# A change to a kernel

A Trainium2 kernel in raw Bass. Each change is traced through the code before it is run; then its result is given, and at the end why.

## The inputs

From the reference program:

~~~python
kernel_name = 'mk_decoder_postln_d1_seqx_r4_2cb7d6'
~~~

The reference program's inputs, by name, type and shape:

~~~text
x: float32 [2, 512, 512]
ctx_2048: float32 [2, 1024, 512]
L0_attn_wq_codes: float32 [512, 2048]
L0_attn_wq_scales: float32 [16, 2048]
L0_attn_bq: float32 [2048]
L0_attn_wk_codes: float32 [512, 2048]
L0_attn_wk_scales: float32 [16, 2048]
L0_attn_bk: float32 [2048]
L0_attn_wv_codes: float32 [512, 2048]
L0_attn_wv_scales: float32 [16, 2048]
L0_attn_bv: float32 [2048]
L0_attn_wo_codes: float32 [2048, 512]
L0_attn_wo_scales: float32 [64, 512]
L0_attn_bo: float32 [512]
L0_xattn_W_qkv: float32 [1536, 512]
L0_xattn_W_o: float32 [512, 512]
L0_xattn_beta_q: float32 []
L0_xattn_beta_k: float32 []
L0_xattn_gate: float32 []
L0_xattn_log_tau: float32 []
L0_ffn_w_gate_up: float32 [4096, 512]
L0_ffn_w_down: float32 [512, 2048]
~~~

## The kernel

This version passes the check below. Parts that the changes do not touch are left out, as marked.

~~~python
from contextlib import ExitStack
import concourse.bass as bass
from concourse import mybir
F32 = mybir.dt.float32
F32R = mybir.dt.float32r
BF16 = mybir.dt.bfloat16
I32 = mybir.dt.int32
ALU = mybir.AluOpType
ACT = mybir.ActivationFunctionType
AX = mybir.AxisListType.X
NB, S, D = 2, 512, 512
NH, HD = 16, 128
SC = float(HD) ** -0.5
NK = 1024
TOPK = 54
NM = 16
WARM = 11
EPS = 1e-5
class Queue:
    def __init__(self, sem):
        self.sem = sem
        self.items = []
        self.n = 0
    def add(self, fn, waits, inc):
        if inc:
            self.n += 1
        self.items.append((waits, fn, inc))
        return (self.sem, self.n)
    def emit(self, eng):
        reached = {}
        for waits, fn, inc in self.items:
            for sem, v in waits:
                if reached.get(id(sem), 0) < v:
                    reached[id(sem)] = v
                    eng.wait_ge(sem, v)
            if fn is None:
                continue
            ins = fn(eng)
            if inc:
                ins.then_inc(self.sem, 1)
def flat(ws):
    out = []
    for w in ws:
        if w is None:
            continue
        if isinstance(w, list):
            out += flat(w)
        else:
            out.append(w)
    return out
def decoder_layer(nc, xT, xn, wq, sq, wk, sk, wv, sv, wo, so, bqk, bv, bo,
                  xwq, xwo, ctxT, ctxn, scal, wg, wu, wd, rq, rk, out):
    with ExitStack() as top:
        def sem(name):
            return top.enter_context(nc.semaphore(name))
        pe, act, dve, pool = (Queue(sem(n)) for n in ("s_pe", "s_act", "s_dve", "s_pool"))
        sp = Queue(None)
        def op(q, fn, *waits):
            return q.add(fn, flat(waits), True)
        class Slot:
            def __init__(self, name):
                self.sem = sem(name)
                self.n = 0
            def load(self, dst, src, *waits, q=sp):
                self.n += 1
                s = self.sem
                q.add(lambda e: e.dma_start(dst, src).then_inc(s, 16), flat(waits), False)
                return (s, 16 * self.n)
        def mm(outp, pairs, *waits, start=True, stop=True, count=True, at={}):
            ws = flat(waits)
            k = len(pairs)
            for i, (a, b) in enumerate(pairs):
                st, sp_ = start and i == 0, stop and i == k - 1
                last = count and i == k - 1
                def f(e, a=a, b=b, st=st, sp_=sp_):
                    return e.matmul(outp, a, b, start=st, stop=sp_)
                tok = pe.add(f, (ws if i == 0 else []) + flat(at.get(i, [])), last)
            return tok
        regs = {}
        def mm_if(outp, pairs, extra, reg, flag, t_flag, *waits, at={}):
            pe.add(lambda e: e.load(regs[reg], flag), flat([t_flag]), False) if t_flag else None
            mm(outp, pairs[:-1], *waits, stop=False, count=False, at=at)
            def f(e):
                with e.If_ne(regs[reg], 0):
                    for a, b in extra:
                        e.matmul(outp, a, b, start=False, stop=False)
            pe.add(f, [], False)
            return mm(outp, pairs[-1:], at.get(len(pairs) - 1), start=False)
        def two(ah, al, bh):
            return [(al, bh), (ah, bh)]
        def three(ah, al, bh, bl):
            return [(al, bh), (ah, bh), (ah, bl)]
        P = [top.enter_context(nc.psum_tensor(f"p{i}", [128, 512], F32)) for i in range(8)]
        def sbt(ctx, name, shape, dt=F32):
            return ctx.enter_context(nc.sbuf_tensor(name, shape, dt))
# ... lines 96 to 118 left out
        JA = sbt(top, "JA", [128, 512], BF16)
# ... lines 120 to 128 left out
        WV = sbt(top, "WV", [128, 2, 4, 512], F32R)
        V = sbt(top, "V", [128, 2, 2, 4, 512], F32R)
        XT = R1[:, 0:8192].rearrange("p (b x k c) -> p b x k c", b=2, x=2, k=4)
        WQK = R1[:, 8192:12288].rearrange("p (s w x k c) -> p s w x k c", s=2, w=2, x=2, k=4)
        RAW = sbt(top, "RAW", [128, 4, 512])
        SCL = sbt(top, "SCL", [128, 4, 512])
        SX0 = sbt(top, "SX0", [128, 1024])
        ph1 = ExitStack()
        QK = sbt(ph1, "QK", [128, 2, 2, 2, 512], F32R)
        PT = sbt(ph1, "PT", [128, 2, 4, 512], F32R)
        OT = sbt(ph1, "OT", [128, 4, 2, 512], F32R)
        WO = sbt(ph1, "WO", [128, 2, 2, 2, 512], F32R)
        PR = sbt(ph1, "PR", [128, 3, 512])
        BO = sbt(ph1, "BO", [128, 512])
        JK = sbt(ph1, "JK", [128, 512], BF16)
        ph1.close()
        ph2 = ExitStack()
        C1 = sbt(ph2, "C1", [128, 8192], F32R)
        SX = sbt(ph2, "SX", [128, 7, 1024])
        SG = sbt(ph2, "SG", [128, 2, 512])
        CN = sbt(ph2, "CN", [128, 2, 2, 512], F32R)
        ph2.close()
        raw_s = [Slot(f"s_raw{i}") for i in range(4)]
        scl_s = [Slot(f"s_scl{i}") for i in range(4)]
        misc_s = Slot("s_misc")
        acc_s = [Slot(f"s_acc{b}") for b in range(2)]
# ... lines 155 to 162 left out
        W = {}
        pend = []
        NJ = 32
        HB = [(2 * p + i, b) for p in range(6) for b in range(2) for i in range(2)]
        HB += [(12 + i, b) for b in range(2) for i in range(4)]
        WJ = []
        for j, (h, b) in enumerate(HB):
            WJ.append(WJ[j - 2] if j >= 2 and HB[j - 2][0] == h else j)
        AVEND = {(h // 4, b): j for j, (h, b) in enumerate(HB)}
        now = [-1]
        checks, sums = [], []
        FL = {}
        def check_lo(key, lo, tl):
            checks.append((now[0], key, lo, tl))
        def run_checks():
            for _ in range(2):
                if not checks or checks[0][0] >= now[0]:
                    return
                _, key, lo, tl = checks.pop(0)
                n, col, ts = FL.setdefault(key, (4 if key[0] == "v" else 2, len(FL), []))
                m = mag[:, col % 8, len(ts):len(ts) + 1]
                T[("JA",)] = op(act, lambda e, lo=lo, m=m: e.activation(JA[:, :], lo, ACT.Abs, accum_out=m),
                                tl, T.get(("JA",)), T.get(("flag", col - 8)))
                ts.append(T[("JA",)])
                if len(ts) == n:
                    sums.append((now[0], key))
        def run_sums():
            while sums and sums[0][0] < now[0]:
                _, key = sums.pop(0)
                n, col, ts = FL[key]
                k, ps = fbank()
                o = ps[0:1, 0:n]
                t = pe.add(lambda e, o=o, col=col, n=n: e.matmul(o, ones[:, 0:1], mag[:, col % 8, 0:n],
                                                                 start=True, stop=True),
                           flat([ts, t_one, bank[5 + k]]), True)
                t = op(act, lambda e, o=o, col=col, n=n: e.activation(fsum[:, 0:n], o, ACT.Copy,
                                                                       accum_out=flag[:, col:col + 1]),
                       t, T.get(("flag", col - 1)))
                bank[5 + k] = T[("flag", col)] = t
        def flag_of(key):
            c = FL[key][1]
            return flag[0:1, c:c + 1].bitcast(I32), T[("flag", c)]
        def piece_a(key, hi, lo, src, ssrc, sview, free, em, el, ready=None, pre=None):
            n = npiece[0]
# ... lines 207 to 210 left out
            else:
                td = raw_s[k].load(RAW[:, k, :], src, raw_free[k])
                ts = scl_s[k].load(SCL[:, k, 0:sview], ssrc, raw_free[k], ready)
                scl = SCL[:, k, :]
            raw = RAW[:, k, :]
            if sview == 128:
                rv = raw.rearrange("p (a c) -> p a c", a=4)
                sv_ = scl[:, 0:128].unsqueeze(1).to_broadcast((128, 4, 128))
            else:
                rv, sv_ = raw, scl
            tm = op(em, lambda e: e.tensor_tensor(rv, rv, sv_, ALU.mult), td, ts)
            th = op(act, lambda e: e.activation(hi, raw, ACT.Copy), tm, free)
            def b():
                tl = op(el, lambda e: e.tensor_tensor(lo, raw, hi, ALU.subtract), th, free)
                raw_free[k] = tl
                W.setdefault(key, []).extend([th, tl])
                if key[:2] not in (("qk", 0), ("qk", 1)):
                    check_lo(key[:2], lo, tl)
            pend.append(b)
        def flush():
            while pend:
                pend.pop(0)()
        def prep_qk(j, w, em=None, el=None, pre=None):
            h, s = HB[j][0], j % 2
            src, ss = ((wq, rq if h > 1 else sq), (wk, rk if h > 1 else sk))[w]
            hi = WQK[:, s, w, 0].rearrange("p a c -> p (a c)")
            lo = WQK[:, s, w, 1].rearrange("p a c -> p (a c)")
            piece_a(("qk", j, w), hi, lo, src[h], bc8(ss, h), 128, T.get(("proj", j - 2, w)),
                    em or pool, el or pool, T[("scr", w)] if h > 1 else None, pre)
        def bc8(ss, h):
            return ss[:, h * 128:(h + 1) * 128].unsqueeze(1).to_broadcast((16, 8, 128))
        def prep_v(g, kt, em=None, el=None):
            ssrc = sv[:, g * 512:(g + 1) * 512].unsqueeze(1).to_broadcast((16, 8, 512))
            piece_a(("v", g), WV[:, 0, kt], WV[:, 1, kt], wv[g, kt], ssrc, 512,
                    T.get(("vproj", g - 1, 1)), em or pool, el or dve)
        def prep_o(h):
            s, i = (h // 2) % 2, h % 2
            ssrc = so[4 * h:4 * h + 4, :].unsqueeze(1).to_broadcast((4, 32, 512))
            piece_a(("o", h // 2), WO[:, s, i, 0], WO[:, s, i, 1], wo[h], ssrc, 512,
                    T.get(("woproj", h // 2 - 2, 1)), pool, pool)
        T = {}
        bank = [None] * 8
        nf = [0]
        def fbank():
            k = nf[0] % 3
            nf[0] += 1
            return k, P[5 + k][:, :]
        evac = []
        def proj_qk(j, w):
            b, s = HB[j][1], j % 2
            k, ps = fbank()
            pairs, extra = [], []
            for kt in range(4):
                wh, wl, xh, xl = WQK[:, s, w, 0, kt], WQK[:, s, w, 1, kt], XT[:, b, 0, kt], XT[:, b, 1, kt]
                pairs += [(wh, xh), (wh, xl)]
                extra.append((wl, xh))
            if HB[j][0] < 2:
                t = mm(ps, pairs + extra, W[("qk", WJ[j], w)], T[("xt", b)], bank[5 + k])
            else:
                f, t_f = flag_of(("qk", WJ[j]))
                t = mm_if(ps, pairs, extra, "qk", f, None if w else t_f, W[("qk", WJ[j], w)], T[("xt", b)], bank[5 + k])
            evac_qk(j, w, k, ps, t)
        def proj_first():
            (kq, pq), (kk, pk) = fbank(), fbank()
            def part(w, ps, kt):
                return mm(ps, [(WQK[:, 0, w, 0, kt], XT[:, 0, 0, kt]), (WQK[:, 0, w, 1, kt], XT[:, 0, 0, kt]),
                               (WQK[:, 0, w, 0, kt], XT[:, 0, 1, kt])], W[("qk", 0, w)][0], T[("xt", 0)][2 * kt],
                          start=kt == 0, stop=kt == 3, at={1: [W[("qk", 0, w)][1]], 2: [T[("xt", 0)][2 * kt + 1]]})
            part(0, pq, 0)
            part(0, pq, 1)
            part(1, pk, 0)
            part(0, pq, 2)
            part(1, pk, 1)
            evac_qk(0, 0, kq, pq, part(0, pq, 3))
            part(1, pk, 2)
            evac_qk(0, 1, kk, pk, part(1, pk, 3))
        def evac_qk(j, w, k, ps, t):
            h, s = HB[j][0], j % 2
            T[("proj", j, w)] = t
            bias = (bqs if h > 1 else bqk_t)[:, w * 16 + h:w * 16 + h + 1]
            hi, lo = QK[:, s, w, 0], QK[:, s, w, 1]
            free = T.get(("S", 4 * (j - 2) + 3))
            th = op(act, lambda e: e.activation(hi, ps, ACT.Identity, bias=bias), t, free, T_BQK, T.get(("bqs",)) if h > 1 else None)
            def lo_():
                tl = op(dve, lambda e: e.scalar_tensor_tensor(
                    out=lo, in0=ps, scalar=bias, in1=hi, op0=ALU.add, op1=ALU.subtract), th, free, T_BQK)
                bank[5 + k] = [th, tl]
                T[("qk", j, w)] = [th, tl]
            evac.append(lo_)
        def proj_v(G, b, tt):
            k, ps = fbank()
            pairs, extra = [], []
            for kt in range(4):
                c = slice(tt * 128, (tt + 1) * 128)
                xh, xl = XT[:, b, 0, kt, c], XT[:, b, 1, kt, c]
                pairs += two(xh, xl, WV[:, 0, kt])
                extra.append((xh, WV[:, 1, kt]))
            f, t_f = flag_of(("v", G))
            t = mm_if(ps, pairs, extra, "v", f, None if tt else t_f, T[("xt", b)], W[("v", G)], bank[5 + k])
            evac_v(G, b, tt, k, ps, t)
        def evac_v(G, b, tt, k, ps, t):
            if tt == 3:
                T[("vproj", G, b)] = t
            hi, lo = V[:, b, 0, tt], V[:, b, 1, tt]
            free = T[("AV", AVEND[G - 1, b])] if G else None
            th = op(act, lambda e: e.activation(hi, ps, ACT.Copy), t, free)
            def lo_():
                tl = op(dve, lambda e: e.tensor_tensor(lo, ps, hi, ALU.subtract), th, free)
                bank[5 + k] = [th, tl]
                T.setdefault(("v", G, b), []).extend([th, tl])
            evac.append(lo_)
        v_first = []
        def proj_v_first(kt):
            if kt == 0:
                v_first.extend([(-1, P[4][:, :])] + [fbank() for _ in range(3)])
            for tt, (k, ps) in enumerate(v_first):
                c = slice(tt * 128, (tt + 1) * 128)
                xh, xl = XT[:, 0, 0, kt, c], XT[:, 0, 1, kt, c]
                t = mm(ps, [(xh, WV[:, 0, kt]), (xl, WV[:, 0, kt]), (xh, WV[:, 1, kt])], T[("xt", 0)],
                       W[("v", 0)][2 * kt], bank[5 + k] if kt == 0 else None, start=kt == 0, stop=kt == 3,
                       at={2: [W[("v", 0)][2 * kt + 1]]})
                if kt == 3:
                    evac_v(0, 0, tt, k, ps, t)
# ... lines 334 to 349 left out
            def add_():
                r = b * 4 + tt
                ta = op(dve, lambda e: e.tensor_tensor(a, ps, a, ALU.add), t, T[("acc", r)])
                bank[5 + k] = ta
                T[("acc", r)] = ta
            evac.append(add_)
        def scores(i):
            j, qt = divmod(i, 4)
            s = j % 2
            c = slice(qt * 128, (qt + 1) * 128)
            ps = P[i % 2][:, :]
            T[("S", i)] = mm(ps, three(QK[:, s, 0, 0, c], QK[:, s, 0, 1, c], QK[:, s, 1, 0], QK[:, s, 1, 1]),
                             T[("qk", j, 0)], T[("qk", j, 1)], T.get(("exp", i - 2)))
            m = nms[:, i % 4:i % 4 + 1]
            nsc = ssc[:, 1:2] if HB[j][0] > 1 else -SC
            tm = op(dve, lambda e: e.tensor_scalar(JK[:, :], ps, nsc, None, ALU.mult, ALU.min, accum_out=m),
                    T[("S", i)], T.get(("max", i - 1)), T.get(("exp", i - 4)))
            T[("max", i)] = tm
        def softexp(i):
            ps = P[i % 2][:, :]
            sc = ssc[:, 0:1] if HB[i // 4][0] > 1 else SC
            m = nms[:, i % 4:i % 4 + 1]
            T[("exp", i)] = op(act, lambda e: e.activation(
                PR[:, i % 3, :], ps, ACT.Exp, bias=m, scale=sc, accum_out=rs[:, i % 4:i % 4 + 1]),
                T[("max", i)], T.get(("T", i - 3)), T.get(("rec", i - 4)), T["vs"] if i == 2 else None)
        def recip(i):
            T[("rec", i)] = op(dve, lambda e: e.reciprocal(ri[:, i % 4:i % 4 + 1], rs[:, i % 4:i % 4 + 1]),
                               T[("exp", i)], T.get(("norm", i - 4)))
        def norm(i):
            p = PR[:, i % 3, :]
            T[("norm", i)] = op(dve, lambda e: e.tensor_scalar(p, p, ri[:, i % 4:i % 4 + 1], None, ALU.mult),
                                T[("rec", i)])
        def transp(i):
# ... lines 383 to 393 left out
            fr = T.get(("AV", j - 1))
            th = op(act, lambda e: e.activation(hi, tv, ACT.Copy), t, fr)
            def lo_():
                tl = op(dve, lambda e: e.tensor_tensor(lo, tv, hi, ALU.subtract), th, fr)
                T[("Tev", i)] = [th, tl]
            evac.append(lo_)
        def av(j):
            h, b = HB[j]
            G, hh = h // 4, h % 4
            c = slice(hh * 128, (hh + 1) * 128)
            pairs = []
            for kt in range(4):
                pairs += three(V[:, b, 0, kt, c], V[:, b, 1, kt, c], PT[:, 0, kt], PT[:, 1, kt])
            ps = P[4][:, :]
            t = mm(ps, pairs, T[("v", G, b)], [T[("Tev", 4 * j + q)] for q in range(4)], T.get(("ot", j - 1)))
            T[("AV", j)] = t
            bias = bv_t[:, h:h + 1]
            hi, lo = OT[:, j % 4, 0], OT[:, j % 4, 1]
            fr = T.get(("otfree", j // 2 - 2))
            th = op(act, lambda e: e.activation(hi, ps, ACT.Identity, bias=bias), t, fr, T_BIAS)
            def lo_():
                tl = op(dve, lambda e: e.scalar_tensor_tensor(
                    out=lo, in0=ps, scalar=bias, in1=hi, op0=ALU.add, op1=ALU.subtract), th, fr, T_BIAS)
                T[("ot", j)] = [th, tl]
            evac.append(lo_)
        def evacs():
            while evac:
                evac.pop(0)()
        t_x = {}
        def load_x(b, kt):
            t_x[b, kt] = x_s[4 * b + kt].load(acc[:, 4 * b + kt], xT[b][:, kt * 512:(kt + 1) * 512])
        def split_x(b, kt):
            raw, hi, lo = acc[:, 4 * b + kt], XT[:, b, 0, kt], XT[:, b, 1, kt]
            td = t_x[b, kt]
            th = op(act, lambda e: e.activation(hi, raw, ACT.Copy), td)
            tl = op(dve, lambda e: e.tensor_tensor(lo, raw, hi, ALU.subtract), th)
            T.setdefault(("xt", b), []).extend([th, tl])
        def load_acc(b):
            t_acc[b] = acc_s[b].load(acc[:, 4 * b:4 * b + 4, :], xn[:, 4 * b:4 * b + 4, :], T[("xt", b)])
        t_acc = [None, None]
        def ln_stats(rows):
            ts = [op(dve, lambda e, r=r: e.bn_stats(st6[:, r, :], acc[:, r]), T[("acc", r)]) for r in rows]
            for r, t in zip(rows, ts):
                T[("mv", r)] = op(dve, lambda e, r=r: e.bn_aggr(mv[:, r, :], st6[:, r, :]), t)
        def ln_rstd(r0, n):
            t = op(act, lambda e: e.activation(sd[:, r0:r0 + n], mv[:, r0:r0 + n, 1], ACT.Sqrt, bias=eps_t[:, 0:1]),
                   [T[("mv", r)] for r in range(r0, r0 + n)], t_eps)
            t = op(dve, lambda e: e.reciprocal(rstd[:, r0:r0 + n], sd[:, r0:r0 + n]), t)
            for r in range(r0, r0 + n):
                T[("rstd", r)] = t
        def ln_apply(r):
            a = acc[:, r]
            T[("acc", r)] = op(dve, lambda e: e.tensor_scalar(
                a, a, mv[:, r, 0:1], rstd[:, r:r + 1], ALU.subtract, ALU.mult), T[("rstd", r)])
        def act_table(f):
            op(act, lambda e: e.activation(dm[:, 0:1], eps_t[:, 0:1], f), t_eps, T.get(("dm",)))
            T[("dm",)] = (act.sem, act.n)
        stage = {"n": 0, "free": [None, None]}
        def staged(ps, hi, lo, t, free, four=False):
            s = stage["n"] % 2
            stage["n"] += 1
            buf = SG[:, s, :]
            if four:
                buf = buf.rearrange("p (a c) -> p a c", a=4)
            tc = op(act, lambda e: e.activation(buf, ps, ACT.Copy), t, stage["free"][s], free, T[("otfree", 15)])
            th = op(act, lambda e: e.activation(hi, ps, ACT.Copy), t, free)
            tl = op(pool, lambda e: e.tensor_tensor(lo, buf, hi, ALU.subtract), tc, th, free)
            stage["free"][s] = tl
            return [tc, th], [th, tl]
        def direct(ps, hi, lo, t, free):
            th = op(act, lambda e: e.activation(hi, ps, ACT.Copy), t, free)
            tl = op(dve, lambda e: e.tensor_tensor(lo, ps, hi, ALU.subtract), th, free)
            return [th, tl], [th, tl]
        def to_T(r, dst, k, into, evac_, free=None):
            tp = P[k][:, :]
# ... lines 469 to 477 left out
            else:
                bank[k], done = direct(tv, hi, lo, t, free)
            T.setdefault(into, []).extend(done)
        def conv(hi, lo, src, free):
            k = npiece[0] % 4
            npiece[0] += 1
            td = raw_s[k].load(RAW[:, k, :], src, raw_free[k])
            raw = RAW[:, k, :]
            th = op(act, lambda e: e.activation(hi, raw, ACT.Copy), td, free)
            tl = op(pool, lambda e: e.tensor_tensor(lo, raw, hi, ALU.subtract), th, free)
            raw_free[k] = tl
            return [th, tl]
        XW = WV
        QX = V
        X2T = R1[:, 0:4096].rearrange("p (x k c) -> p x k c", x=2, k=4)
        OX = X2T
        CT0 = R1[:, 4096:12288].rearrange("p (k x c) -> p k x c", k=4, x=2)
        PX = R1[:, 4096:12288].rearrange("p (x k c) -> p x k c", x=2, k=8)
        CT1 = C1[:, :].rearrange("p (k x c) -> p k x c", k=4, x=2)
        CT = (CT0, CT1)
        WD = C1[:, 0:3072].rearrange("p (s x c) -> p s x c", s=3, x=2)
        HH = C1[:, 3072:5120].rearrange("p (s x c) -> p s x c", s=2, x=2)
        CN2 = C1[:, 5120:8192].rearrange("p (s x c) -> p s x c", s=3, x=2)
        WF = V[:, 0].rearrange("p x k c -> p (x k c)").rearrange("p (s x c) -> p s x c", s=4, x=2)
        X3 = (V[:, 1], R1[:, 4096:8192].rearrange("p (x k c) -> p x k c", x=2, k=4))
        HF = SX0[:, :].rearrange("p (s c) -> p s c", s=2)
        SCLW = SCL[:, :, :].rearrange("p (s a) c -> p s (a c)", s=2)
        WX = (SCLW[:, 0, :], SX[:, 0, :])
        def load_xw(src, kt, free):
            T.setdefault(("xw", src), []).extend(
                conv(XW[:, 0, kt], XW[:, 1, kt], (xwq, xwo)[src][:, kt], free))
        def load_ct(b, n, free):
            kt, c = n // 2, slice((n % 2) * 512, (n % 2 + 1) * 512)
            T.setdefault(("ct", b), []).extend(conv(CT[b][:, kt, 0, c], CT[b][:, kt, 1, c], ctxT[b][:, kt, c], free))
        def q_proj(b, m, k, halves=(0, 1)):
            ps = P[k][:, halves[0] * 256:halves[-1] * 256 + 256]
# ... lines 514 to 519 left out
            if halves[-1] == 0:
                return
            ps, hi, lo = P[k][:, :], QX[:, b, 0, m], QX[:, b, 1, m]
            fr = T[("AV", AVEND[3, b])]
            bank[k], done = (staged if b else direct)(ps, hi, lo, t, fr)
            T[("qx", b, m)] = done
        def sx(n):
            return (SX0[:, :], SCLW[:, 1, :])[n] if n < 2 else SX[:, n - 1, :]
        def xs(n, hf, k):
            b, qt = divmod(n, 4)
            ps = P[k][:, :]
            c, cc = slice(qt * 128, (qt + 1) * 128), slice(hf * 512, (hf + 1) * 512)
            pairs = []
            for m in range(4):
                pairs += three(QX[:, b, 0, m, c], QX[:, b, 1, m, c], CT[b][:, m, 0, cc], CT[b][:, m, 1, cc])
            assert len(T[("ct", b)]) == 16
            t = mm(ps, pairs, T[("ct", b)], bank[k], at={3 * m: T[("qx", b, m)] for m in range(4)})
            T[("xsl", b)] = t
            o = sx(n)[:, cc]
            free = T_SCL if n < 2 else T[("otfree", min(12 + n, 15))]
            t = op(act, lambda e: e.activation(o, ps, ACT.Copy, scale=cf[:, 7:8]), t, T_CF, free)
            bank[k] = t
            T.setdefault(("s", n), []).append(t)
        def topk(n):
            s, z = sx(n), n % 2
# ... lines 545 to 580 left out
        gen = streams()
        def run(k):
            for _ in range(k):
                next(gen, None)
        def until(n):
            while ("rix", n) not in T:
                next(gen, None)
        def tx(n, hf, k):
            until(n)
            qt = n % 4
            c = slice(qt * 128, (qt + 1) * 128)
            tp = P[k][:, :]
            for a in range(4):
                cs = slice(hf * 512 + a * 128, hf * 512 + (a + 1) * 128)
                cd = slice(a * 128, (a + 1) * 128)
                t = pe.add(lambda e, cs=cs, cd=cd: e.transpose(tp[:, cd], sx(n)[:, cs], ident[:, :]),
                           flat([T[("px", n)], bank[k]]) if a == 0 else [], a == 3)
            T[("TX", n)] = t
            tv = tp.rearrange("p (a c) -> p a c", a=4)
            hi, lo = PX[:, 0, 4 * hf:4 * hf + 4, c], PX[:, 1, 4 * hf:4 * hf + 4, c]
            bank[k], done = direct(tv, hi, lo, t, None) if n == 3 else staged(tv, hi, lo, t, None, True)
            T.setdefault(("ptx", n), []).extend(done)
        cn_n = [0]
        def cn(s, x):
            return CN[:, s, x] if s < 2 else CN2[:, s - 2, x]
        def load_cn():
            n = cn_n[0]
            if n == 32:
                return
            cn_n[0] += 1
            b, kt, s = n // 16, n % 8, n % 5
            free = T.get(("cnuse", n - 5))
            if n < 2:
                free = [T[("TE", 127)], T[("bo",)]]
            elif n < 5:
                free = T[("xsl", 1)]
            T[("cn", n)] = conv(cn(s, 0), cn(s, 1), ctxn[b, kt], free)
        def avx(n, ms, banks, q):
            b, kt, s = n // 16, n % 8, n % 5
            px = [T[("ptx", 4 * b + i)] for i in range(q.start // 128, q.stop // 128)]
            for m, k in zip(ms, banks):
                c = slice(m * 128, (m + 1) * 128)
                t = mm(P[k][:, q], three(cn(s, 0)[:, c], cn(s, 1)[:, c], PX[:, 0, kt, q], PX[:, 1, kt, q]),
                       T[("cn", n)], px, bank[k] if kt == 0 and q.start == 0 else None, start=kt == 0, stop=kt == 7)
                T[("avm", m)] = t
            T[("cnuse", n)] = t
        def ox(b, ms, banks, q):
            for m, k in zip(ms, banks):
                bk, T[("ox", b, m, q.start)] = direct(P[k][:, q], OX[:, 0, m, q], OX[:, 1, m, q], T[("avm", m)], None)
                bank[k] = bk
        def w_o(b, tt, k):
            r, half = 4 * b + tt, tt // 2
            until(r)
            ps = P[k][:, :]
            c = slice(tt * 128, (tt + 1) * 128)
            pairs = []
            for m in range(4):
                pairs += three(OX[:, 0, m, c], OX[:, 1, m, c], XW[:, 0, m], XW[:, 1, m])
            t = mm(ps, pairs, T[("xw", 1)], bank[k],
                   at={3 * m: T[("ox", b, m, 0 if b else half * 256)] for m in range(4)})
            a = acc[:, r]
            bank[k] = T[("acc", r)] = op(dve, lambda e: e.scalar_tensor_tensor(
                out=a, in0=ps, scalar=rix[:, r:r + 1], in1=a, op0=ALU.mult, op1=ALU.add), t, T[("acc", r)], T[("rix", r)])
        def ln2(b, half, steps=0):
            r = 4 * b + 2 * half
            ln_stats([r, r + 1])
            run(steps)
            ln_rstd(r, 2)
            ln_apply(r)
            ln_apply(r + 1)
        def x3t(b, tt, k):
            to_T(4 * b + tt, X3[b], k, ("x3", b, tt // 2), "direct", T[("xsl", 1)])
        def load_gu(n):
            if n < 2 * NM:
                m, s = n % NM, n % 2
                free = T[("gu", n - 2)] if n > 1 else T[("xsl", 0)]
                T[("wf", n)] = [conv(WF[:, 2 * s + i, 0], WF[:, 2 * s + i, 1], src, free)
                                for i, src in enumerate((wg[m], wu[m]))]
        def load_wd(n):
            if n < 2 * NM:
                free = T[("down", n - 3)] if n > 2 else T[("xsl", 1)]
                T[("wd", n)] = conv(WD[:, n % 3, 0], WD[:, n % 3, 1], wd[n % NM], free)
        def gu(n, banks, halves=(0, 1)):
            b, s = n // NM, n % 2
            c = slice(halves[0] * 256, halves[-1] * 256 + 256)
            for i in range(2):
                k = banks[i]
                pairs = []
                for kt in range(4):
                    d = slice(kt * 128, (kt + 1) * 128)
                    pairs += three(WF[:, 2 * s + i, 0, d], WF[:, 2 * s + i, 1, d], X3[b][:, 0, kt, c], X3[b][:, 1, kt, c])
                T[("g", n, i)] = mm(P[k][:, c], pairs, T[("wf", n)][i], [T[("x3", b, h)] for h in halves],
                                    bank[k] if halves[0] == 0 else None)
            T[("gu", n)] = T[("g", n, 1)]
        def act_gu(n, banks):
            s = n % 2
            kg, ku = banks
            g, u = P[kg][:, :], P[ku][:, :]
            hf, hi, lo = HF[:, s, :], HH[:, s, 0, :], HH[:, s, 1, :]
            fr = [T.get(("down", n - 2)), T[("xsl", 1)]]
            t = op(act, lambda e: e.activation(hf, g, ACT.Silu), T[("g", n, 0)], T.get(("hl", n - 2)), T[("TX", 1)])
            bank[kg] = t
            t = op(dve, lambda e: e.tensor_tensor(hf, u, hf, ALU.mult), T[("g", n, 1)], t)
            bank[ku] = t
            a = op(act, lambda e: e.activation(hi, hf, ACT.Copy), t, fr)
            T[("hl", n)] = [a, op(dve, lambda e: e.tensor_tensor(lo, hf, hi, ALU.subtract), a, fr)]
        def down(n):
            m, s = n % NM, n % 2
            for tt in range(4):
                c = slice(tt * 128, (tt + 1) * 128)
                t = mm(P[tt][:, :], three(HH[:, s, 0, c], HH[:, s, 1, c], WD[:, n % 3, 0], WD[:, n % 3, 1]),
                       T[("hl", n)], T[("wd", n)], bank[tt] if m == 0 else None, start=m == 0, stop=m == NM - 1)
                T[("dn", tt)] = t
            T[("down", n)] = t
        out_s = Slot("s_out")
        def ffn_end(b):
            act_table(ACT.Sqrt)
            for tt in range(4):
                r = 4 * b + tt
                a, ps = acc[:, r], P[tt][:, :]
                bank[tt] = T[("acc", r)] = op(dve, lambda e, a=a, ps=ps: e.tensor_tensor(a, ps, a, ALU.add),
                                              T[("dn", tt)], T[("acc", r)])
            ln_stats(range(4 * b, 4 * b + 4))
            ln_rstd(4 * b, 4)
            for r in range(4 * b, 4 * b + 4):
                ln_apply(r)
                T[("out",)] = out_s.load(out[r], acc[:, r], T[("acc", r)])
        sr = SX0[:, 0:512].rearrange("p (w c) -> p w c", w=2)
        sx_ = SX0[:, 512:1024].rearrange("p (w c) -> p w c", w=2)
# ... lines 710 to 714 left out
        def factor_load():
            t = None
            for w, ss in enumerate((sq, sk)):
                sc0_s.load(sr[:, w], ss.rearrange("a (b c) -> (a b) c", c=256))
                t = sc0_s.load(ref[:, w:w + 1], ss[0:1, 0:1].to_broadcast((128, 1)))
            return t
        dif_t = []
        def factor_a(t_s, w):
            td = dif_t
            a, x = sr[:, w].bitcast(I32), sx_[:, w].bitcast(I32)
            t = op(dve, lambda e, a=a, x=x, w=w: e.tensor_tensor(
                x, a, refi[:, w:w + 1].to_broadcast((128, 256)), ALU.bitwise_xor), t_s)
            t = op(dve, lambda e, x=x: e.tensor_tensor(x, x, k1.to_broadcast((128, 256)), ALU.bitwise_and), t, t_k1)
            td.append(op(dve, lambda e, x=x, w=w: e.tensor_reduce(dif[:, w:w + 1], x, AX, ALU.max), t))
        def factor_b(t_s):
            td = dif_t
            k, ps = fbank()
            t = pe.add(lambda e: e.matmul(ps[:, 0:2], ones[:, 0:1].to_broadcast((128, 128)), dif, start=True, stop=True),
                       flat([td, t_one, bank[5 + k]]), True)
            tn = op(dve, lambda e: e.tensor_scalar(neq, ps[:, 0:2], 0.0, None, ALU.is_gt), t)
            bank[5 + k] = tn
            t = op(dve, lambda e: e.tensor_scalar(mski, neq, 8388607.0, -8388608.0, ALU.mult, ALU.add), tn)
            for w in range(2):
                a = sr[:, w].bitcast(I32)
                tm = op(dve, lambda e, a=a, w=w: e.tensor_tensor(
                    a, a, mski[:, w:w + 1].to_broadcast((128, 256)), ALU.bitwise_and), t)
                T[("scr", w)] = scr_s[w].load((rq, rk)[w].rearrange("a (b c) -> (a b) c", c=256), sr[:, w], tm)
            t = op(dve, lambda e: e.tensor_tensor(cmi, refi, k1.to_broadcast((128, 2)), ALU.bitwise_and), t_s, t_k1)
            one_i = ones[:, 0:1].bitcast(I32).to_broadcast((128, 2))
            t = op(dve, lambda e: e.tensor_tensor(cmi, cmi, one_i, ALU.bitwise_or), t, t_one)
            t1 = op(dve, lambda e: e.tensor_scalar(tmp, cm, -1.0, 1.0, ALU.mult, ALU.add), t)
            t1 = op(dve, lambda e: e.tensor_tensor(tmp, tmp, neq, ALU.mult), t1, tn)
            tc = op(dve, lambda e: e.tensor_tensor(cc, tmp, cm, ALU.add), t1)
            tr = op(dve, lambda e: e.reciprocal(rc, cc), tc)
            for w in range(2):
                T[("bqs",)] = op(dve, lambda e, w=w: e.tensor_scalar(
                    bqs[:, w * 16:w * 16 + 16], bqk_t[:, w * 16:w * 16 + 16], rc[:, w:w + 1], None, ALU.mult), tr, T_BQK)
            t = op(dve, lambda e: e.tensor_scalar(ssc[:, 0:1], cc[:, 0:1], cc[:, 1:2], SC, ALU.mult, ALU.mult), tc)
            T[("ssc",)] = op(dve, lambda e: e.tensor_scalar(ssc[:, 1:2], ssc[:, 0:1], -1.0, None, ALU.mult), t)
        for n in range(WARM):
            pe.add(lambda e: e.matmul(P[7][:, 0:128], ones[:, 0:1].to_broadcast((128, 128)),
                                      ones[:, 0:1].to_broadcast((128, 128)), start=True, stop=True),
                   [] if n else [t_one], False)
        pre_q = (raw_s[0].load(RAW[:, 0, :], wq[0]), scl_s[0].load(SCL[:, 0, 0:128], bc8(sq, 0), q=act), SCL[:, 0, :])
        pre_k = (raw_s[1].load(RAW[:, 1, :], wk[0], q=act), scl_s[1].load(SCL[:, 1, 0:128], bc8(sk, 0), q=act), SCL[:, 1, :])
        for kt in range(4):
            load_x(0, kt)
        T_BQK = bqk_s.load(bqk_t[:, :], bqk)
        sv0 = PR[:, 2, :]
        t_sv0 = sv0_s.load(sv0, sv[:, 0:512].unsqueeze(1).to_broadcast((16, 8, 512)))
        prep_qk(0, 0, dve, dve, pre_q)
        flush()
        split_x(0, 0)
        split_x(0, 1)
        prep_qk(0, 1, pool, dve, pre_k)
        flush()
        split_x(0, 2)
        split_x(0, 3)
        wv0 = []
        for kt in range(4):
            k = (2 + kt) % 4
            wv0.append(raw_s[k].load(RAW[:, k, :], wv[0, kt], raw_free[k]))
        misc_s.load(bv_t[:, :], bv)
        T_BIAS = misc_s.load(sc_t[:, :], scal)
        for kt in range(4):
            load_x(1, kt)
        t_s = factor_load()
        def prep_v_first(kt, em):
            piece_a(("v", 0), WV[:, 0, kt], WV[:, 1, kt], None, None, 512, None, em, dve, None, (wv0[kt], t_sv0, sv0))
        prep_v_first(0, pool)
        proj_first()
        flush()
        evacs()
        proj_v_first(0)
        prep_v_first(1, dve)
        flush()
        scores(0)
        prep_v_first(2, pool)
        flush()
        softexp(0)
        scores(1)
        prep_v_first(3, pool)
        softexp(1)
        flush()
        now[0] = 0
        run_checks()
        run_checks()
        T["vs"] = list(W[("v", 0)])
        recip(0)
        norm(0)
        prep_qk(1, 0)
        prep_qk(1, 1)
        for kt in range(1, 4):
            proj_v_first(kt)
        evacs()
        split_x(1, 0)
        split_x(1, 1)
        now[0] = 1
        run_sums()
        flush()
        def add_bo(r):
            T[("acc", r)] = T[("bo",)] = op(pool, lambda e: e.tensor_tensor(acc[:, r], acc[:, r], BO[:, :], ALU.add),
                                            t_acc[r // 4], T["bo_load"])
        def coefficients():
            g_, lt, bq_, bk_ = (sc_t[:, i:i + 1] for i in range(4))
            t = op(act, lambda e: e.activation(cf[:, 0:1], g_, ACT.Exp, scale=-1.0), T_BIAS)
            t2 = op(act, lambda e: e.activation(cf[:, 1:2], lt, ACT.Exp))
            t = op(dve, lambda e: e.tensor_scalar(cf[:, 2:3], cf[:, 0:1], 1.0, None, ALU.add), t)
            t = op(dve, lambda e: e.reciprocal(cf[:, 3:4], cf[:, 2:3]), t)
            ta = op(dve, lambda e: e.tensor_scalar(cf[:, 4:5], cf[:, 3:4], -1.0, 1.0, ALU.mult, ALU.add), t)
            tb = op(dve, lambda e: e.tensor_scalar(cf[:, 5:6], cf[:, 3:4], bq_, None, ALU.mult), t)
            t = op(dve, lambda e: e.scalar_tensor_tensor(out=cf[:, 6:7], in0=cf[:, 4:5], scalar=bk_,
                                                         in1=cf[:, 5:6], op0=ALU.mult, op1=ALU.add), ta, tb)
            T_CF = op(dve, lambda e: e.tensor_scalar(cf[:, 7:8], cf[:, 6:7], cf[:, 1:2], float(D) ** -0.5,
                                                     ALU.mult, ALU.mult), t, t2)
            return T_CF
        for i in range(4 * NJ):
            j, qt = divmod(i, 4)
            now[0] = i
            if i + 1 < 4 * NJ:
                recip(i + 1)
            if qt < 2 and j + 1 < NJ:
                proj_qk(j + 1, qt)
            if i + 1 < 4 * NJ:
                norm(i + 1)
            if qt == 3:
                transp(i)
            if qt == 0 and j > 0:
                av(j - 1)
            if qt >= 2 and j >= 2:
                proj_o(j // 2 - 1, 2 * (j % 2) + qt - 2)
            if qt >= 2:
                u = j % 8
                if u < 2 and j >= 8:
                    proj_v(j // 8, 1, 2 * u + qt - 2)
                elif j < 2:
                    proj_v(0, 1, 2 * j + qt - 2)
                elif u >= 6 and j < 24:
                    proj_v(j // 8 + 1, 0, 2 * (u - 6) + qt - 2)
            if qt < 3:
                transp(i)
            if i + 2 < 4 * NJ:
                scores(i + 2)
            run_sums()
            evacs()
            if i + 2 < 4 * NJ:
                softexp(i + 2)
            run_checks()
            todo = []
            if j % 8 in (4, 5) and qt < 2 and j < 24:
                todo.append(lambda: prep_v(j // 8 + 1, 2 * (j % 8 - 4) + qt))
            if qt >= 2 and j + 3 < NJ and WJ[j + 3] == j + 3:
                todo.append(lambda: prep_qk(j + 3, qt - 2))
            if qt >= 2 and (j % 4 == 0 and j < 28 or j == 26):
                todo.append(lambda: prep_o((j // 2 if j < 24 else j - 12) + qt - 2))
            if not todo:
                flush()
            for f in todo:
                f()
                while len(pend) > 1:
                    pend.pop(0)()
            if j == 0 and qt < 2:
                split_x(1, 2 + qt)
            if j == 0 and qt == 3:
                load_acc(0)
                load_acc(1)
            if i in (3, 4):
                factor_a(t_s, i - 3)
            if i == 5:
                factor_b(t_s)
                T["bo_load"] = bo_s.load(BO[:, :], bo.to_broadcast((128, 512)), T[("bqs",)], T[("ssc",)])
            if i == 8:
                T_CF = coefficients()
            if j in (2, 4):
                add_bo(2 * (j - 2) + qt)
            if j in (28, 29) and qt >= 2:
                load_xw(0, 2 * (j - 28) + qt - 2, T[("vproj", 3, 1)])
            if (j, qt) == (29, 0):
                ln_stats([0, 1])
            if (j, qt) == (29, 3):
                ln_stats([2, 3])
                ln_rstd(0, 4)
            if (j, qt) == (30, 0):
                for r in range(4):
                    ln_apply(r)
            if j == 30 and qt in (1, 2):
                for r in (2 * qt - 2, 2 * qt - 1):
                    k, _ = fbank()
                    to_T(r, X2T, 5 + k, ("x2t", 0, r // 2), "direct")
            if 122 <= i <= 124:
# ... lines 905 to 910 left out
            if i == 125:
                T_SCL = list(raw_free)
            if i in (125, 126):
                for hf in range(2):
                    k, _ = fbank()
                    xs(i - 125, hf, 5 + k)
                run(i - 124)
            if i >= 126:
                for n in (2 * (i - 126), 2 * (i - 126) + 1):
                    load_ct(1, n, T[("S", 127)])
            if i == 127:
                run(2)
        flush()
        T[("TE", 127)] = [T[("Tev", 127)], T[("exp", 127)], T[("norm", 127)]]
        bank[0:2] = [T[("exp", 126)], T[("exp", 127)]]
        bank[2:4] = [T[("Tev", 126)], T[("Tev", 127)]]
        ALL, LEFT, RIGHT = slice(0, 512), slice(0, 256), slice(256, 512)
        xs(2, 0, 0)
        run(1)
        av(NJ - 1)
        xs(2, 1, 1)
        run(1)
        evacs()
        bank[4] = T[("ot", NJ - 1)]
        for n in range(4, 8):
            load_ct(1, n, T[("AV", 31)])
        run(3)
        for tt in range(4):
            proj_o(NJ // 2 - 1, tt)
            evacs()
            if tt == 1:
                act_table(ACT.Sqrt)
                ln_stats([4, 5])
                ln_rstd(4, 2)
# ... lines 945 to 947 left out
        ln_stats([6, 7])
        run(1)
        ln_rstd(6, 2)
        xs(3, 0, 0)
        ln_apply(6)
        ln_apply(7)
        run(1)
        for r in (4, 5):
            to_T(r, X2T, r, ("x2t", 1, 0), "staged")
        xs(3, 1, 1)
        run(2)
        for r in (6, 7):
            to_T(r, X2T, r, ("x2t", 1, 1), "staged")
        act_table(ACT.Exp)
        load_gu(0)
        for m in range(4):
            q_proj(1, m, 4 + m, (0,))
            run(1)
        for m in range(4):
            run(2)
            q_proj(1, m, 4 + m, (1,))
        run(2)
        load_gu(1)
        xs(4, 0, 2)
        run(2)
        xs(4, 1, 3)
        run(2)
        load_cn()
        load_cn()
        xs(5, 0, 0)
        run(2)
        xs(5, 1, 1)
        run(2)
        for kt in range(4):
            load_xw(1, kt, T[("qlast", 1)])
        for n in (0, 1):
            for hf in range(2):
                tx(n, hf, 4 + 2 * n + hf)
        for n in (6, 7):
            for hf in range(2):
                xs(n, hf, 2 * (n % 2) + hf)
                run(2)
        for _ in range(3):
            load_cn()
        for kt in range(8):
            avx(kt, range(4), range(4), LEFT)
            if kt < 3:
                load_cn()
            if kt < 7:
                run(2 if kt < 2 else 1)
        ox(0, range(4), range(4), LEFT)
        load_cn()
        load_cn()
        run(1)
        w_o(0, 0, 4)
        run(2)
        w_o(0, 1, 5)
        until(2)
        for hf in range(2):
            tx(2, hf, 6 + hf)
        load_cn()
        until(3)
        for hf in range(2):
            tx(3, hf, 6 + hf)
        load_cn()
        load_cn()
        ln2(0, 0, 2)
        for n in range(3):
            load_wd(n)
        for kt in range(8):
            avx(8 + kt, range(4), range(4), RIGHT)
            if kt < 3:
                load_cn()
            if kt < 4:
                run(1)
            if kt in (4, 5):
                x3t(0, kt - 4, 2 + kt)
        ox(0, range(4), range(4), RIGHT)
        act_table(ACT.Sqrt)
        w_o(0, 2, 4)
        run(1)
        w_o(0, 3, 5)
        ln2(0, 1)
        act_table(ACT.Silu)
        gu(0, (0, 1), (0,))
        for tt in (2, 3):
            x3t(0, tt, 4 + tt)
        gu(1, (4, 5), (0,))
        gu(0, (0, 1), (1,))
        act_gu(0, (0, 1))
        gu(1, (4, 5), (1,))
        act_gu(1, (4, 5))
        load_gu(2)
        load_gu(3)
        run(2)
        down(0)
        load_wd(3)
        def tx_pair(n):
            until(n)
            for hf in range(2):
                tx(n, hf, 6 + hf)
        def avx1(part, kts):
            ms = (2 * part, 2 * part + 1)
            for kt in kts:
                avx(16 + 8 * part + kt, ms, (6, 7), ALL)
                load_cn()
                run(1)
            if kts[-1] == 7:
                ox(1, ms, (6, 7), ALL)
        def x3_pair(half):
            x3t(1, 2 * half, 6)
            x3t(1, 2 * half + 1, 7)
        def wo_pair(half):
            w_o(1, 2 * half, 6)
            w_o(1, 2 * half + 1, 7)
            ln2(1, half)
        before = {7: lambda: tx_pair(5), 12: lambda: tx_pair(7), 14: lambda: wo_pair(0), 15: lambda: x3_pair(0)}
        after = {6: lambda: tx_pair(4), 11: lambda: tx_pair(6), 12: lambda: avx1(0, range(8)),
                 13: lambda: avx1(1, range(8)), 14: lambda: wo_pair(1), 15: lambda: x3_pair(1)}
        for n in range(2, 2 * NM + 1):
# ... lines 1068 to 1076 left out
            if n in after:
                after[n]()
            run(5)
            down(n - 1)
            load_wd(n + 2)
# ... lines 1082 to 1086 left out
        def _(e):
            sp.emit(e)
        @block.tensor
        def _(e):
            regs.update((n, e.alloc_register("lo_" + n)) for n in ("qk", "v", "o"))
            pe.emit(e)
        @block.vector
        def _(e):
            dve.emit(e)
        @block.scalar
        def _(e):
            act.emit(e)
        @block.gpsimd
        def _(e):
            pool.emit(e)
def kernel(**inputs):
# ... lines 1103 to 1107 left out
    def qk(w):
        return w.reshape(16, 4, 8, 16, 128).transpose(3, 0, 2, 1, 4).reshape(16, 128, 512)
    def rows(w):
        return w.reshape(4, 128, -1).transpose(1, 0, 2)
    x, ctx = a["x"], a["ctx_2048"]
    gu = a["L0_ffn_w_gate_up"]
    def inner(w):
        return w.reshape(16, 128, 4, 128).transpose(0, 3, 2, 1).reshape(16, 128, 512)
    arrays = {
        "xT": x.reshape(2, 512, 16, 4, 8).transpose(0, 2, 4, 3, 1).reshape(2, 128, 2048),
        "xn": x.reshape(8, 128, 512).transpose(1, 0, 2),
        "wq": qk(a["L0_attn_wq_codes"]), "sq": a["L0_attn_wq_scales"],
        "wk": qk(a["L0_attn_wk_codes"]), "sk": a["L0_attn_wk_scales"],
        "wv": a["L0_attn_wv_codes"].reshape(16, 4, 8, 4, 512).transpose(3, 1, 0, 2, 4).reshape(4, 4, 128, 512),
        "sv": a["L0_attn_wv_scales"],
# ... lines 1123 to 1135 left out
    for name, v in arrays.items():
        v = np.ascontiguousarray(v)
        sent["in_" + name] = v
        args[name] = nc.dram_tensor("in_" + name, v.shape, mb.dt.from_np(v.dtype), kind="ExternalInput").ap()
    for name in ("rq", "rk"):
        args[name] = nc.dram_tensor(name, (16, 2048), mb.dt.float32, kind="Internal").ap()
    args["out"] = nc.dram_tensor("out_x", (8, 128, 512), mb.dt.float32, kind="ExternalOutput").ap()
    decoder_layer(nc, **args)
    r = run_bass_kernel_spmd(nc, [sent], core_ids=[0])
    return r.results[0]["out_x"].reshape(2, 512, 512)
~~~

## The check

Each version is built for the chip and then run in the instruction-level simulator with its race detector on. The run must end, and the outputs must be finite and agree with the reference within bounds. A version can fail by a data race, a semaphore race, a deadlock, NaN or inf, wrong values, a read of memory that it has not written, or a refusal by the build. The simulator fills memory that was never written with NaN and refuses most reads of bytes that still belong to an earlier tile. The race detector takes semaphore waits and drains, with what follows from them, as order. Queue order serves between TensorE's matmuls and transposes, except in the row-tile case below; on another engine it does not order a compute instruction's write after an earlier compute instruction's read, whatever the distance. It also counts as data races, when nothing orders them, two engines on one PSUM bank and 32-partition quadrant, reads included; two matmuls from different row tiles of one tiling mode into one bank and quadrant; and two Pool instructions in which different Q7 cores both read or both write the same 16 partitions, the cores being counted from each operand's start partition. A wait on an engine's compute instruction covers its earlier compute instructions. Most reads of SBUF or PSUM bytes last written under another tensor's name are refused, padding included.

## Change 1, to the kernel above

~~~diff
--- before.py
+++ after.py
@@ -983,10 +983,6 @@
         for n in (0, 1):
             for hf in range(2):
                 tx(n, hf, 4 + 2 * n + hf)
-        for n in (6, 7):
-            for hf in range(2):
-                xs(n, hf, 2 * (n % 2) + hf)
-                run(2)
         for _ in range(3):
             load_cn()
         for kt in range(8):
@@ -1002,6 +998,14 @@
         w_o(0, 0, 4)
         run(2)
         w_o(0, 1, 5)
+        for n in (6, 7):
+            for hf in range(2):
+                xs(n, hf, 4 + 2 * (n % 2) + hf)
+                run(2)
+        ln2(0, 0, 2)
+        for tt in (0, 1):
+            x3t(0, tt, 4 + tt)
+        act_table(ACT.Silu)
         until(2)
         for hf in range(2):
             tx(2, hf, 6 + hf)
@@ -1011,7 +1015,6 @@
             tx(3, hf, 6 + hf)
         load_cn()
         load_cn()
-        ln2(0, 0, 2)
         for n in range(3):
             load_wd(n)
         for kt in range(8):
@@ -1020,8 +1023,6 @@
                 load_cn()
             if kt < 4:
                 run(1)
-            if kt in (4, 5):
-                x3t(0, kt - 4, 2 + kt)
         ox(0, range(4), range(4), RIGHT)
         act_table(ACT.Sqrt)
         w_o(0, 2, 4)
~~~

### Trace

1. Hunks in order.
 - Hunk 1 removes `xs(n, hf, 2 * (n % 2) + hf)` for n = 6, 7 (banks 0..3) and eight `run` steps, ahead of the three `load_cn()`.
 - Hunk 2 puts those xs calls after `w_o(0, 1, 5)` in banks 4..7, then `ln2(0, 0, 2)`, x3t(0, 0/1) in banks 4 and 5, and a Silu table load.
 - Hunk 3 removes the later `ln2(0, 0, 2)`.
 - Hunk 4 removes x3t from banks 6 and 7 inside the RIGHT loop.

2. What goes with the removed block. `xs` sets `T[("xsl", b)] = t`, with b = 1 for n = 6, 7. At the three `load_cn()` calls (n = 2, 3, 4), `free = T[("xsl", 1)]` was the token of xs(7,1). It is now the token of xs(5,1), because xs(5,1) is the last b = 1 call issued. Bank waits change too: avx(0) in banks 0..3 now follows xs(4) and xs(5), whose evacuations set `bank[k] = t`, so those banks are still guarded.

3. Do the n = 2, 3, 4 targets overlap what xs(6) and xs(7) read? `CT1 = C1[:, :]` is viewed as (k 4, x 2, c 1024), so k starts at 2048k. `CN2 = C1[:, 5120:8192]` has three slots of 1024 columns:
 - n = 2 writes 5120..6143, which is CT1 k=2, x=1.
 - n = 3 writes 6144..7167, which is k=3, x=0.
 - n = 4 writes 7168..8191, which is k=3, x=1.
 xs(6) reads `CT[b][:, m, 0, cc]` and `CT[b][:, m, 1, cc]` for m = 0..3, so it reads all three. These chunks are issued before xs(6), whose own context wait is only through `T[("ct", b)]`, the old tokens. xs(6) and xs(7) therefore multiply by ctxn chunks instead of context rows, and rows 6 and 7 get wrong scores.

4. Are the n = 2..4 writes ordered against xs(6)? avx(2), avx(3) and avx(4) wait on `T[("cn", n)]`, which holds the Scalar and Pool tokens, and they precede xs(6) on TensorE. Those writes are ordered: wrong data, no race. Within the LEFT loop n = 5, 6, 7 are loaded; n = 7 (slot 2, CN2[0]) is waited for by avx(7). That one is ordered too.

5. After `ox`, two more `load_cn()` give n = 8 and n = 9, slots 3 and 4.
 - n = 8 writes hi 6144..6655 on Scalar and lo 6656..7167 on Pool.
 - n = 9 writes hi 7168..7679 on Scalar and lo 7680..8191 on Pool.
 - Their free tokens are cnuse(3) and cnuse(4), both before xs(6).
 - Their completions go into T[("cn",8)] and T[("cn",9)], first waited for by avx(8) and avx(9), after xs(7).
 xs(6,0) reads columns 6144..6655 and 7168..7679; xs(6,1) reads 6656..7167 and 7680..8191.

6. Does another wait close this? xs(6,0) waits on bank[4] and xs(6,1) on bank[5], Vector tokens from w_o. The printed w_o chain waits on TensorE, acc and rix. Vector waits in `ox` reach Scalar only before n = 8. rix comes from the streams, whose body is left out; it might bring in a later Scalar token, but no printed line brings TensorE a Pool token after n = 9's lo. xs(7) in banks 6 and 7 waits on tx(1) evacuations, older still. The engines have separate instruction streams and synchronise only through semaphores, as the Trainium skill's big-picture page states. So Pool's write and TensorE's read of the same C1 columns are unordered by the printed lines.

7. Later loads: n = 12 (CN2[0]) follows on Scalar the xs(7) evacuations, which waited on TensorE; Pool's lo waits on that Scalar op. Closed. load_wd reads the refreshed xsl token of xs(7,1). Closed.

8. x3t(0, 0/1) writes X3[0] = V[:, 1], the QX bytes of b = 1. It is issued after xs(7) with `T[("xsl", 1)]` of xs(7,1). Closed. Banks 4 and 5 wait on the xs(6) evacuations, and tx(2) in 6 and 7 on those of xs(7). Closed.

9. ln2(0,0) needs acc rows 0 and 1, set by w_o(0,0) and w_o(0,1), already issued. The extra Silu load writes only `dm`, serialised through T[("dm",)]. Closed. Whether streams can reach topk(6) before T[("s",6)] exists is in left-out lines; before xs(6) only rix 0 and 1 are forced.

10. Weighing: wrong scores for rows 6 and 7 are certain from step 3. The race of step 5 stands in the same reads, and the detector would meet it during the run, before outputs are compared. Only hidden stream waits could order it. The forecast is a data race on C1 between the n = 8/9 context loads and xs(6)/xs(7), with wrong values behind it.

Verdict before the run: it fails with a data race (chance of passing: 3 in 100).

### Result

The version failed with a data race.

~~~text
RaceCondition: Single-core race (core 0)
READ(C1) without proper synchronization with prior op WRITE(C1) which is Activation instruction #659, but this READ is only synchronized with Activation instructions through #658.
Prior Instruction I-10545 : ACT Activation wait:S[s_raw0]>=448 out=[dt.float32r@C1_set+6144:[[8192, 128], [1, 512]]] in=[dt.float32@RAW_set:[[2048, 128], [1, 512]], 0, 1, 0] func=ActivationFunctionType.Copy  update:S[s_act]++1
Current Instruction I-5252 :  PE Matmult out=[dt.float32@p4_set:[[512, 128], [1, 512]]] in=[dt.float32r@C1_set+6144:[[8192, 128], [1, 512]], dt.float32r@V_set+7936:[[8192, 128], [1, 128]]] start_tensor_calc=False stop_tensor_calc=False tile_size=(128, 128) tile_position=(0, 0) 
~~~

## Why change 1 failed

Another version passed the same check. Against the failing version (the hunks that bear on the fault; 9 others are left out):

~~~diff
--- before.py
+++ after.py
@@ -983,6 +979,10 @@
         for n in (0, 1):
             for hf in range(2):
                 tx(n, hf, 4 + 2 * n + hf)
+        for n in (6, 7):
+            for hf in range(2):
+                xs(n, hf, 2 * (n % 2) + hf)
+                run(2)
         for _ in range(3):
             load_cn()
         for kt in range(8):
@@ -998,14 +998,6 @@
         w_o(0, 0, 4)
         run(2)
         w_o(0, 1, 5)
-        for n in (6, 7):
-            for hf in range(2):
-                xs(n, hf, 4 + 2 * (n % 2) + hf)
-                run(2)
-        ln2(0, 0, 2)
-        for tt in (0, 1):
-            x3t(0, tt, 4 + tt)
-        act_table(ACT.Silu)
         until(2)
         for hf in range(2):
             tx(2, hf, 6 + hf)
~~~

`load_cn` recycles C1 columns that `xs` still needs. The message's read has weight columns `V_set+7936` (4096 + 2048 + 3·512 + 256: QX b=1, low part, m=3, qt=2), moving columns `C1_set+6144`, and output p4. That is `xs(6, 0, 4)`. Column 6144 is CT1 k=3, high part, and also the start of CN2 slot 1, which `load_cn` fills at n = 3 and n = 8. `load_ct(1, 6)` writes the same columns, but xs waits for it through `T[("ct", 1)]`, and n = 3 was waited for by avx(3), so the write, Activation #659, is the high half of n = 8. Its `free` is only `cnuse` of 3. TensorE had synchronised through #658, the last `ox` copy, which Scalar is given just before n = 8 and which w_o(0, 0) already waits on.

In the failing version `T[("xsl", 1)]` at the three `load_cn()` calls is still xs(5,1)'s token, so the context was already overwritten by n = 3. In the passing version xs(6) and xs(7) come first, so n = 2 to 4 wait for xs(7,1), and n = 8 waits for avx(3), which now follows xs(7,1) on TensorE. The repair moves the xs calls back ahead of these loads, and in the same hunk drops `ln2`, `x3t` and a Silu load from the later place: a cure, not a silencing.

A chip would be harmed: the Trainium skill's big-picture page calls unsynchronised access to the same memory a real hazard, and the code shows xs(6) would read overwritten context in any case (not run). The deciding rule, that TensorE needs a wait covering the Scalar write, comes from the message.

The trace in hindsight. The forecast was right. Steps 3 and 5 decided it: the recounted slots agree, n = 3 and n = 8 both starting at 6144 and n = 9 at 7168, and the reported read is xs(6,0). Step 6 rested partly on the left-out streams for a later Scalar token; the result settles that, since TensorE was covered only through #658. Step 6 argued the gap from Pool's low half, while the message reports the Scalar high half, which step 5 had listed. The wrong scores of step 3, a second fault, were not reached in the run; the passing version lacks them, because its n = 2 to 4 loads wait for xs(7,1). Step 9's doubt about topk(6) did not stop the build, since the version reached the simulator.

To carry over. When consumers of a buffer are moved later, list every load that reuses its bytes through an aliased view and check that its stored "free" token, as set at the time of issue, comes from the last moved consumer or from a later compute instruction of that consumer's engine.
